# Chunk order of the row sweep, pairing of chunks in the raw quarters, and placement of the high y part on ScalarE

A Trainium2 kernel in raw Bass, reviewed for correctness before it was run.

## The reference

~~~python
import numpy as np
import jax
import jax.numpy as jnp
def _softmax(x, axis=-1):
    return jax.nn.softmax(x, axis=axis)
def _gelu(x):
    return jax.nn.gelu(x, approximate=True)
def _silu(x):
    return jax.nn.silu(x)
def _sigmoid(x):
    return jax.nn.sigmoid(x)
def _layernorm(x, axis=-1, eps=1e-05):
    m = jnp.mean(x, axis=axis, keepdims=True)
    v = jnp.var(x, axis=axis, keepdims=True)
    return (x - m) / jnp.sqrt(v + eps)
def _scatter_add(tgt, idx, src, axis=0):
    return tgt.at[idx].add(src)
def _segment_sum(src, seg, n):
    return jax.ops.segment_sum(src, seg, n)
kernel_name = 'mk_adj_resnorm_d1_adj_r2_5ab0a3'
def setup_inputs(seed: int=0):
    np.random.seed(seed)
    _w = jnp.asarray
    def _rec_inputs():
        import jax
        import jax.numpy as jnp
        _gk = jax.random.key(seed)
        x = -0.0002928 + 1 * jax.random.normal(jax.random.fold_in(_gk, 1), (8192, 256), jnp.float32)
        _a = jax.random.bernoulli(jax.random.fold_in(_gk, 2), 0.00195312, (8192, 8192))
        _a = jnp.logical_or(_a, jnp.swapaxes(_a, -1, -2))
        _a = jnp.logical_or(_a, jnp.eye(8192, dtype=bool))
        _af = _a.astype(jnp.float32)
        _af = _af * jax.random.uniform(jax.random.fold_in(_gk, 3), (8192, 8192), jnp.float32, 0.05, 1)
        adj = _af
        return (x, adj)
    x, adj = _rec_inputs()
    def _L0_gnn_setup():
        import jax, jax.numpy as jnp
        import numpy as np
        EPS = 1e-08
        key = jax.random.key(seed)
        k1, k2, k3, k4 = jax.random.split(key, 4)
        N, IN, OUT = (4096, 256, 256)
        x = jax.random.normal(k1, (N, IN), dtype=jnp.float32)
        adj = jax.random.uniform(k2, (N, N), dtype=jnp.float32)
        W = jax.random.normal(k3, (OUT, IN), dtype=jnp.float32) * (1.0 / np.sqrt(IN))
        b = jax.random.normal(k4, (OUT,), dtype=jnp.float32) * 0.01
        return {'x': x, 'adj': adj, 'W': W, 'b': b}
    _L0_gnn_all = _L0_gnn_setup()
    _L0_gnn_in = {k: v for k, v in _L0_gnn_all.items() if k in ('W', 'b')}
    del _L0_gnn_all
    return {'x': x, 'adj': adj, 'L0_gnn_W': _L0_gnn_in['W'], 'L0_gnn_b': _L0_gnn_in['b']}
def reference(x, adj, L0_gnn_W, L0_gnn_b):
    import jax
    import jax.numpy as jnp
    def _L0_gnn_ref(x, adj, W, b):
        import jax, jax.numpy as jnp
        import numpy as np
        EPS = 1e-08
        deg = adj.sum(axis=1)
        dis = (deg + EPS) ** (-0.5)
        a_norm = dis[:, None] * adj * dis[None, :]
        h = a_norm @ x
        return h @ W.T + b
    x = _layernorm(x + _L0_gnn_ref(x, adj, L0_gnn_W, L0_gnn_b), axis=-1)
    return x
_drawn_inputs = setup_inputs
def setup_inputs(seed=0):
    import zlib
    import numpy as np
    out = dict(_drawn_inputs(seed))
    spreads = {}
    factors = {'L0_gnn_b': 6.272}
    for name, (base, spread) in spreads.items():
        noise = np.random.default_rng([zlib.crc32(name.encode()), seed]).standard_normal(out[name].shape)
        drawn = base * np.exp(spread * noise) if base else spread * noise
        out[name] = jnp.asarray(drawn.astype(out[name].dtype))
    for name, factor in factors.items():
        out[name] = (out[name] * factor).astype(out[name].dtype)
    return out
~~~

## The kernel before

This version passed the check below.

~~~python
import concourse.bass as bass
from concourse import mybir
from concourse.alu_op_type import AluOpType as ALU
from contextlib import ExitStack
F32 = mybir.dt.float32
F32R = mybir.dt.float32r
ACT = mybir.ActivationFunctionType
AX_X = mybir.AxisListType.X
P = 128
N = 8192
D = 256
Q = 32
PANELS = N // P
TILES = 8
CHUNKS = PANELS // TILES
GROUPS = CHUNKS
CW = TILES * P
QUARTERS = 4
QW = N // QUARTERS
ROWGROUPS = P // Q
RING = 3
DEG_EPS = 1e-8
NORM_EPS = 1e-5
FIRST_CHUNKS = TILES * sum(range(GROUPS))
FIRST_PANELS = PANELS - TILES
TURN = CHUNKS + 1
FOLD_AFTER = 0
SPREAD_AFTER, SAVE_AFTER, DEGREES_AFTER, Y_AFTER = 0, 1, 2, 5
def dve_rows(g, k):
    return {0: (4, 4, 4, 4, 2, 1, 0, 0), 2: (4, 4, 4, 0, 0, 0, 0, 0)}.get(k, (0,) * GROUPS)[g]
def sums_before(g, k, idle):
    return TILES * sum(dve_rows(j, k) != idle for j in range(g))
def place_of(c):
    return (c, 0) if c < QUARTERS else (CHUNKS - 1 - c, 1)
def rows_order(g):
    return [c for c in (0, 1, 2, 6, 5, 3, 4) if c < g]
def split_by(g, k):
    return -(-(k + 1) * g // QUARTERS)
def rows_base(g):
    return TILES * sum(range(g))
def cols_base(g):
    return FIRST_CHUNKS + TILES * TURN * g
def ring_slot(t, period):
    return 1 if period > 1 and period % RING == 1 and t == period - 1 else t % RING
def ring_distances():
    periods = [("rows", g, g) for g in range(1, GROUPS)] + [("cols", g, TURN) for g in range(GROUPS // 2)]
    used, n, found = {}, 0, {}
    for sweep, g, period in periods:
        least = [RING] * period
        for _ in range(TILES):
            for t in range(period):
                slot = ring_slot(t, period)
                least[t] = min(least[t], n - used.get(slot, -RING))
                used[slot] = n
                n += 1
        found[sweep, g] = least
    return found
def gnn_kernel(nc, adj_rows, adj_cols, x, x_t, w_t, bias, out, partial):
    x_panels = x.rearrange("(n p) d -> n p d", p=P)
    out_panels = out.rearrange("(n p) d -> n p d", p=P)
    ctx = ExitStack()
    with ctx:
        def sb(name, shape, dt=F32):
            return ctx.enter_context(nc.sbuf_tensor(name, shape, dt))
        def sem(name):
            return ctx.enter_context(nc.semaphore(name))
        raw = sb("raw", [P, QUARTERS, QW])
        tr = sb("tr", [P, 2, CW])
        hi = sb("hi", [P, RING, CW], F32R)
        lo = sb("lo", [P, RING, CW], F32R)
        y = sb("y", [P, PANELS, 2 * D], F32R)
        wt_sb = sb("wt_sb", [P, 2, D])
        xt_sb = sb("xt_sb", [P, 2, P])
        bias_sb = sb("bias_sb", [P, D])
        same_row = sb("same_row", [P, Q])
        minus_half = sb("minus_half", [P, 1])
        ones = sb("ones", [P, 1])
        sums = sb("sums", [P, 2, QUARTERS, ROWGROUPS])
        row_sum = sb("row_sum", [P, ROWGROUPS])
        spread = sb("spread", [P, ROWGROUPS, Q])
        deg_col = sb("deg_col", [P, 1])
        dis = sb("dis", [P, PANELS])
        spill = sb("spill", [P, D])
        raw_more = sb("raw_more", [P, CW])
        res = tr[:, 0, :].rearrange("p (i j d) -> p i j d", i=2, j=2)
        part = tr[:, 1, :].rearrange("p (i j d) -> p i j d", i=2, j=2)
        z = sb("z", [P, 2, D])
        stats = sb("stats", [P, 6])
        mean_var = sb("mean_var", [P, 2])
        var_eps = sb("var_eps", [P, 1])
        rstd = sb("rstd", [P, 1])
        prod = ctx.enter_context(nc.psum_tensor("prod", [P, 2, 2 * D], F32))
        y_ps = ctx.enter_context(nc.psum_tensor("y_ps", [P, 2 * D], F32))
        deg_ps = ctx.enter_context(nc.psum_tensor("deg_ps", [P, 2 * D], F32))
        unused = ctx.enter_context(nc.psum_tensor("unused", [P, ROWGROUPS, QW // ROWGROUPS], F32))
        rows_in = [sem(f"rows_in{k}") for k in range(QUARTERS)]
        cols_in = [sem(f"cols_in{k}") for k in range(TURN)]
        const_in = sem("const_in")
        xt_in = sem("xt_in")
        res_in = sem("res_in")
        consts_made = sem("consts_made")
        act_summed = [sem(f"act_summed{k}") for k in range(QUARTERS)]
        dve_summed = [sem(f"dve_summed{k}") for k in range(QUARTERS)]
        transposed = sem("transposed")
        hi_done = sem("hi_done")
        lo_done = sem("lo_done")
        chunk_used = sem("chunk_used")
        row_sum_done = sem("row_sum_done")
        spread_done = sem("spread_done")
        fold_done = sem("fold_done")
        deg_done = sem("deg_done")
        dis_done = sem("dis_done")
        y_ps_done = sem("y_ps_done")
        y_hi_done = sem("y_hi_done")
        y_done = sem("y_done")
        half_read = sem("half_read")
        prod_read = sem("prod_read")
        spill_out = sem("spill_out")
        res_done = sem("res_done")
        z_done = sem("z_done")
        stats_done = sem("stats_done")
        mean_var_done = sem("mean_var_done")
        var_done = sem("var_done")
        rstd_done = sem("rstd_done")
        out_done = sem("out_done")
        out_stored = [sem(f"out_stored{j}") for j in range(2)]
        block = ctx.enter_context(nc.Block())
        def wait_apart(eng, semaphore, count):
            eng.compute_val(count)
            eng.wait_ge(consts_made, 3 + ROWGROUPS)
            eng.wait_ge(semaphore, count)
        def raw_chunk(slot):
            return raw[:, slot // 2, slot % 2 * CW:(slot % 2 + 1) * CW] if slot < CHUNKS else raw_more[:, :]
        distances = ring_distances()
        def wait_summed(wait, g, q, k):
            if dve_rows(g, k) < ROWGROUPS:
                wait(act_summed[k], sums_before(g, k, ROWGROUPS) + q + 1)
            if dve_rows(g, k) > 0:
                wait(dve_summed[k], sums_before(g, k, 0) + q + 1)
        def turn_chunk(g, t):
            return (0, g + t) if t < CHUNKS - g else (1, t - 1)
        def turn_panels(g, i):
            return g * TILES + i, (GROUPS - 1 - g) * TILES + i
        def res_loads(g, i):
            return (3 * TILES if g > 0 else 0) + max(g - 1, 0) * 4 * TILES + (4 if g > 0 else 3) * (i + 1)
        @block.sync
        def _(sp):
            def load_quarter(p, k):
                sp.dma_start(raw[:, k, :], adj_rows[p, k, :, :]).then_inc(rows_in[k], 16)
            def wait_quarter_used(g, p, q, k):
                wait_summed(lambda semaphore, count: wait_apart(sp, semaphore, count), g, q, k)
                places = [t for t, c in enumerate(rows_order(g)) if place_of(c)[0] == k]
                if places:
                    wait_apart(sp, transposed, rows_base(g) + q * g + places[-1] + 1)
            for k in range(QUARTERS):
                load_quarter(0, k)
            for g in range(GROUPS):
                last = g == GROUPS - 1
                with sp.Fori(0, TILES - 1 if last else TILES) as q:
                    p = g * TILES + q
                    for k in range(QUARTERS):
                        wait_quarter_used(g, p, q, k)
                        load_quarter(p + 1, k)
            def load_chunk(g, i, t):
                j, c = turn_chunk(g, t)
                sp.dma_start(raw_chunk(t), adj_cols[turn_panels(g, i)[j], c, :, :]).then_inc(cols_in[t], 16)
            def load_res(g, i):
                turn = g * TILES + i
                if not isinstance(turn, int) or turn > 0:
                    wait_apart(sp, res_in, 16 * res_loads(g, i - 1))
                if not isinstance(turn, int) or turn > 1:
                    wait_apart(sp, z_done, 2 * turn - 2)
                for j, p in enumerate(turn_panels(g, i)):
                    sp.dma_start(res[:, i % 2, j, :], x_panels[p, :, :]).then_inc(res_in, 16)
                    if g > 0 or j > 0:
                        sp.dma_start(part[:, i % 2, j, :], partial[p, :, :]).then_inc(res_in, 16)
            load_chunk(0, 0, TURN - 1)
            for t in range(CHUNKS):
                if t % 2 == 0:
                    wait_quarter_used(GROUPS - 1, PANELS - 1, TILES - 1, t // 2)
                load_chunk(0, 0, t)
            sp.wait_ge(lo_done, FIRST_CHUNKS)
            sp.wait_ge(spill_out, 16 * FIRST_PANELS)
            load_res(0, 0)
            def load_turn(g, i):
                for t in range(TURN):
                    wait_apart(sp, lo_done, cols_base(g) + (i - 1) * TURN + t + 1)
                    load_chunk(g, i, t)
                    if t == 2:
                        load_res(g, i)
            load_turn(0, 1)
            for g in range(GROUPS // 2):
                with sp.Fori(2 if g == 0 else 0, TILES) as i:
                    load_turn(g, i)
        @block.gpsimd
        def _(pool):
            pool.dma_start(wt_sb[:, :, :], w_t).then_inc(const_in, 16)
            pool.dma_start(bias_sb[:, :], bias).then_inc(const_in, 16)
            pool.dma_start(xt_sb[:, :, :], x_t[0, :, :, :]).then_inc(xt_in, 16)
            pool.memset(minus_half[:, :], -0.5).then_inc(consts_made, 1)
            pool.memset(ones[:, :], 1.0).then_inc(consts_made, 1)
            pool.memset(same_row[:, :], 0.0).then_inc(consts_made, 1)
            for a in range(ROWGROUPS):
                pool.wait_ge(consts_made, 3 + a)
                pool.affine_select(out=same_row[:, :], in_=same_row[:, :], compare_op=ALU.not_equal, fill=1.0,
                                   base=-Q * a, pattern=[[-1, Q]], channel_multiplier=1).then_inc(consts_made, 1)
            def powers(p):
                wait_apart(pool, deg_done, p + 1)
                pool.tensor_tensor(dis[:, bass.ds(p, 1)], deg_col[:, :], minus_half[:, :], ALU.pow)\
                    .then_inc(dis_done, 1)
            def store_partial(p):
                pool.wait_ge(prod_read, p - TILES + 1)
                pool.dma_start(partial[p, :, :], spill[:, :]).then_inc(spill_out, 16)
            def load_xt(p):
                pool.wait_ge(y_ps_done, p)
                pool.dma_start(xt_sb[:, :, :], x_t[p, :, :, :]).then_inc(xt_in, 16)
            with pool.Fori(1, TILES + 1) as p:
                powers(p - 1)
                load_xt(p)
            with pool.Fori(TILES + 1, PANELS) as p:
                powers(p - 1)
                load_xt(p)
                store_partial(p - 1)
            powers(PANELS - 1)
            store_partial(PANELS - 1)
            def add_bias(g, i):
                wait_apart(pool, res_in, 16 * res_loads(g, i))
                for j in range(2):
                    pool.tensor_tensor(res[:, i % 2, j, :], res[:, i % 2, j, :], bias_sb[:, :], ALU.add)\
                        .then_inc(res_done, 1)
            def finish(g, i):
                for j, p in enumerate(turn_panels(g, i)):
                    done = 2 * (g * TILES + i) + j + 1
                    pool.wait_ge(var_done, done)
                    pool.tensor_tensor(rstd[:, :], var_eps[:, :], minus_half[:, :], ALU.pow).then_inc(rstd_done, 1)
                    pool.wait_ge(out_done, done)
                    pool.dma_start(out_panels[p, :, :], z[:, j, :]).then_inc(out_stored[j], 16)
            for g in range(GROUPS // 2):
                with pool.Fori(0, TILES) as i:
                    add_bias(g, i)
                    finish(g, i)
            for j in range(2):
                pool.wait_ge(out_stored[j], 16 * PANELS // 2)
        @block.scalar
        def _(act):
            def sum_quarter(g, q, k):
                p = g * TILES + q
                act.wait_ge(rows_in[k], 16 * (p + 1))
                before = [j for j in range(k) if dve_rows(g, j) < ROWGROUPS]
                if before:
                    act.wait_ge(act_summed[before[-1]], sums_before(g, before[-1], ROWGROUPS) + q + 1)
                elif not isinstance(p, int) or p > 0:
                    act.wait_ge(act_summed[QUARTERS - 1], p)
                for r in range(dve_rows(g, k), ROWGROUPS):
                    ins = act.activation(unused[:, r, :], raw[:, k, r * QW // ROWGROUPS:(r + 1) * QW // ROWGROUPS],
                                         ACT.Copy, accum_out=sums[:, p % 2, k, r:r + 1])
                ins.then_inc(act_summed[k], 1)
            def high_part(src, n, slot, distance):
                used = n - distance + 1
                if not isinstance(used, int) or used > 0:
                    act.wait_ge(chunk_used, used)
                act.activation(hi[:, slot, :], src, ACT.Copy).then_inc(hi_done, 1)
            def y_high(p):
                act.wait_ge(dis_done, p + 1)
                act.wait_ge(y_ps_done, p + 1)
                act.activation(y[:, p, 0:D], y_ps[:, 0:D], ACT.Copy, scale=dis[:, bass.ds(p, 1)])\
                    .then_inc(y_hi_done, 1)
            def rows_panel(g, q):
                p, n0 = g * TILES + q, rows_base(g) + q * g
                if not isinstance(p, int) or p > 1:
                    act.wait_ge(row_sum_done, p - 1)
                for k in range(QUARTERS):
                    if dve_rows(g, k) < ROWGROUPS:
                        sum_quarter(g, q, k)
                    if k == QUARTERS - 1 and (not isinstance(p, int) or p > 0):
                        y_high(p - 1)
                    for c in range(split_by(g, k - 1), split_by(g, k)):
                        act.wait_ge(transposed, n0 + c + 1)
                        high_part(tr[:, c % 2, :], n0 + c, ring_slot(c, g), distances["rows", g][c])
            for g in range(GROUPS):
                peeled = {0: 2, 1: 1}.get(g, 0)
                for q in range(peeled):
                    rows_panel(g, q)
                with act.Fori(peeled, TILES) as q:
                    rows_panel(g, q)
            def cols_turn(g, i):
                for t in range(TURN):
                    act.wait_ge(cols_in[t], 16 * (g * TILES + i + 1))
                    high_part(raw_chunk(t), cols_base(g) + i * TURN + t, ring_slot(t, TURN),
                              distances["cols", g][t])
                    if (g, t) == (0, 1) and isinstance(i, int):
                        y_high(PANELS - 1)
            cols_turn(0, 0)
            for g in range(GROUPS // 2):
                with act.Fori(1 if g == 0 else 0, TILES) as i:
                    cols_turn(g, i)
        @block.vector
        def _(dve):
            dve.wait_ge(consts_made, 3 + ROWGROUPS)
            def transpose(g, n0, c):
                split = n0 + c - 1 if c >= 2 else n0
                if not isinstance(split, int) or split > 0:
                    dve.wait_ge(lo_done, split)
                k, half = place_of(rows_order(g)[c])
                blocks = raw[:, k, :].rearrange("p (r t c) -> p t r c", r=ROWGROUPS, c=Q)
                blocks = blocks[:, half * TILES:(half + 1) * TILES]
                dve.transpose(tr[:, c % 2, :].rearrange("p (t r c) -> p t r c", t=TILES, c=Q), blocks)\
                    .then_inc(transposed, 1)
            def low_part(src, n, slot):
                dve.wait_ge(hi_done, n + 1)
                dve.tensor_tensor(lo[:, slot, :], src, hi[:, slot, :].bitcast(F32), ALU.subtract)\
                    .then_inc(lo_done, 1)
            def sum_quarter(g, p, k):
                rows = dve_rows(g, k)
                dve.wait_ge(rows_in[k], 16 * (p + 1))
                dve.tensor_reduce(sums[:, p % 2, k, 0:rows],
                                  raw[:, k, :].rearrange("p (r c) -> p r c", r=ROWGROUPS)[:, 0:rows, :],
                                  AX_X, ALU.add).then_inc(dve_summed[k], 1)
            def spread_sums(g, q):
                p = g * TILES + q
                for k in range(QUARTERS):
                    wait_summed(dve.wait_ge, g, q, k)
                dve.tensor_reduce(row_sum[:, :], sums[:, p % 2, :, :].rearrange("p k r -> p r k"), AX_X, ALU.add)\
                    .then_inc(row_sum_done, 1)
                dve.wait_ge(row_sum_done, p + 1)
                if not isinstance(p, int) or p > 0:
                    dve.wait_ge(fold_done, p)
                dve.tensor_tensor(spread[:, :, :], same_row[:, None, :].to_broadcast([P, ROWGROUPS, Q]),
                                  row_sum[:, :, None].to_broadcast([P, ROWGROUPS, Q]), ALU.mult)\
                    .then_inc(spread_done, 1)
            def degrees(p):
                dve.wait_ge(fold_done, p + 1)
                if not isinstance(p, int) or p > 0:
                    dve.wait_ge(dis_done, p)
                dve.tensor_scalar(deg_col[:, :], deg_ps[:, 0:1], DEG_EPS, None, ALU.add).then_inc(deg_done, 1)
            def y_low(p):
                dve.wait_ge(y_hi_done, p + 1)
                dve.scalar_tensor_tensor(out=y[:, p, D:2 * D], in0=y_ps[:, 0:D], scalar=dis[:, bass.ds(p, 1)],
                                         in1=y[:, p, 0:D].bitcast(F32), op0=ALU.mult, op1=ALU.subtract)\
                    .then_inc(y_done, 1)
            def save_partial(p, chunks):
                m = p - TILES
                dve.wait_ge(chunk_used, chunks)
                if not isinstance(m, int) or m > 0:
                    dve.wait_ge(spill_out, 16 * m)
                dve.tensor_copy(spill[:, :], prod[:, p % 2, D:2 * D]).then_inc(half_read, 1)
                dve.wait_ge(half_read, m + 1)
                dve.tensor_tensor(spill[:, :], prod[:, p % 2, 0:D], spill[:, :], ALU.add).then_inc(prod_read, 1)
            def rows_panel(g, q, with_last, with_partial):
                p, n0 = g * TILES + q, rows_base(g) + q * g
                before = (g - 1, TILES - 1) if isinstance(q, int) and q == 0 else (g, q - 1)
                def next_transpose(c):
                    dve.wait_ge(rows_in[place_of(rows_order(g)[c])[0]], 16 * (p + 1))
                    transpose(g, n0, c)
                if g > 0:
                    next_transpose(0)
                for c in range(max(g, 1)):
                    last = c >= g - 1
                    if c + 1 < g:
                        next_transpose(c + 1)
                    if g > 0:
                        low_part(tr[:, c % 2, :], n0 + c, ring_slot(c, g))
                    if with_last and c == SPREAD_AFTER:
                        spread_sums(*before)
                    if c == 0 and dve_rows(g, 0) > 0:
                        sum_quarter(g, p, 0)
                    if with_partial and (c == SAVE_AFTER or last and c < SAVE_AFTER):
                        save_partial(p - 1, n0)
                    if with_last and (c == DEGREES_AFTER or last and c < DEGREES_AFTER):
                        degrees(p - 1)
                    if with_last and (c == Y_AFTER or last and c < Y_AFTER):
                        y_low(p - 1)
                    if last and dve_rows(g, 2) > 0:
                        sum_quarter(g, p, 2)
            for g in range(GROUPS):
                peeled = 2 if g <= 1 else 1
                for q in range(peeled):
                    rows_panel(g, q, with_last=g + q > 0, with_partial=g * TILES + q > TILES)
                with dve.Fori(peeled, TILES) as q:
                    rows_panel(g, q, with_last=True, with_partial=g > 0)
            spread_sums(GROUPS - 1, TILES - 1)
            def add_up(g, i, j):
                p, seq = turn_panels(g, i)[j], 2 * (g * TILES + i) + j
                m = FIRST_PANELS + seq
                chunks = cols_base(g) + i * TURN + (CHUNKS - g if j == 0 else TURN)
                ours = part[:, i % 2, j, :]
                dve.wait_ge(chunk_used, chunks)
                dve.wait_ge(res_done, seq + 1)
                if g > 0 or not isinstance(i, int) or i > 0:
                    dve.wait_ge(out_stored[j], 16 * (g * TILES + i))
                if g > 0 or j > 0:
                    dve.tensor_tensor(ours, prod[:, j, D:2 * D], ours, ALU.add).then_inc(half_read, 1)
                else:
                    dve.tensor_copy(ours, prod[:, j, D:2 * D]).then_inc(half_read, 1)
                dve.wait_ge(half_read, m + 1)
                dve.tensor_tensor(ours, prod[:, j, 0:D], ours, ALU.add).then_inc(prod_read, 1)
                dve.wait_ge(prod_read, m + 1)
                dve.scalar_tensor_tensor(out=z[:, j, :], in0=ours, scalar=dis[:, bass.ds(p, 1)],
                                         in1=res[:, i % 2, j, :], op0=ALU.mult, op1=ALU.add).then_inc(z_done, 1)
                wait_apart(dve, z_done, seq + 1)
                dve.bn_stats(stats[:, :], z[:, j, :]).then_inc(stats_done, 1)
                wait_apart(dve, stats_done, seq + 1)
                dve.bn_aggr(mean_var[:, :], stats[:, :]).then_inc(mean_var_done, 1)
                dve.wait_ge(mean_var_done, seq + 1)
                dve.tensor_scalar(var_eps[:, :], mean_var[:, 1:2], NORM_EPS, None, ALU.add).then_inc(var_done, 1)
            def normalise(g, i, j):
                dve.wait_ge(rstd_done, 2 * (g * TILES + i) + j + 1)
                dve.tensor_scalar(z[:, j, :], z[:, j, :], mean_var[:, 0:1], rstd[:, :], ALU.subtract, ALU.mult)\
                    .then_inc(out_done, 1)
            def finish(g, i, t, before):
                for (of_g, of_i), place in ((before, t + TURN), ((g, i), t)):
                    for j in range(2):
                        end = CHUNKS - of_g if j == 0 else TURN
                        if of_i is not None and place == end + 1 + j:
                            add_up(of_g, of_i, j)
                        if of_i is not None and place == end + 2 + j:
                            normalise(of_g, of_i, j)
            def cols_turn(g, i, before):
                for t in range(TURN):
                    low_part(raw_chunk(t), cols_base(g) + i * TURN + t, ring_slot(t, TURN))
                    finish(g, i, t, before)
                    if before[1] is None:
                        if t == 0:
                            degrees(PANELS - 1)
                        if t == 1:
                            save_partial(PANELS - 1, FIRST_CHUNKS)
                        if t == 3:
                            y_low(PANELS - 1)
            for g in range(GROUPS // 2):
                cols_turn(g, 0, (g - 1, TILES - 1) if g > 0 else (0, None))
                if g == 0:
                    cols_turn(0, 1, (0, 0))
                with dve.Fori(2 if g == 0 else 1, TILES) as i:
                    cols_turn(g, i, (g, i - 1))
            for j, step in ((1, add_up), (1, normalise)):
                step(GROUPS // 2 - 1, TILES - 1, j)
        @block.tensor
        def _(pe):
            def fold_sums(p):
                pe.wait_ge(spread_done, p + 1)
                if not isinstance(p, int) or p > 0:
                    pe.wait_ge(deg_done, p)
                pe.matmul(deg_ps[:, 0:1], spread[:, :, :].rearrange("p r c -> p (r c)"), ones[:, :],
                          start=True, stop=True).then_inc(fold_done, 1)
            def x_w(p):
                pe.wait_ge(xt_in, 16 * (p + 1))
                if not isinstance(p, int) or p > 0:
                    pe.wait_ge(y_done, p)
                for h in range(2):
                    ins = pe.matmul(y_ps[:, 0:D], xt_sb[:, h, :], wt_sb[:, h, :], start=h == 0, stop=h == 1)
                ins.then_inc(y_ps_done, 1)
            def multiply(bank, n, slot, c, first, last):
                pe.wait_ge(lo_done, n + 1)
                for t in range(TILES):
                    tile = c * TILES + t
                    cols = slice(t * P, (t + 1) * P)
                    def by_high(stop):
                        return pe.matmul(prod[:, bank, :], hi[:, slot, cols], y[:, tile, :],
                                         start=first and t == 0, stop=stop)
                    def by_low():
                        return pe.matmul(prod[:, bank, D:2 * D], lo[:, slot, cols], y[:, tile, 0:D],
                                         start=False, stop=False)
                    if t < TILES - 1:
                        by_high(False)
                        by_low()
                    else:
                        by_low()
                        by_high(last).then_inc(chunk_used, 1)
            def rows_panel(g, q, with_last):
                p, n0 = g * TILES + q, rows_base(g) + q * g
                m = p - TILES
                if with_last and g <= 1:
                    fold_sums(p - 1)
                    x_w(p - 1)
                if g > 0 and (not isinstance(m, int) or m > 1):
                    pe.wait_ge(prod_read, m - 1)
                for t, c in enumerate(rows_order(g)):
                    if c == g - 1:
                        pe.wait_ge(y_done, TILES * g)
                    multiply(p % 2, n0 + t, ring_slot(t, g), c, t == 0, t == g - 1)
                    if g > 1 and t == FOLD_AFTER:
                        fold_sums(p - 1)
                        x_w(p - 1)
            pe.wait_ge(const_in, 32)
            for g in range(GROUPS):
                peeled = 2 if g <= 1 else 0
                for q in range(peeled):
                    rows_panel(g, q, with_last=g + q > 0)
                with pe.Fori(peeled, TILES) as q:
                    rows_panel(g, q, with_last=True)
            fold_sums(PANELS - 1)
            x_w(PANELS - 1)
            for g in range(GROUPS // 2):
                with pe.Fori(0, TILES) as i:
                    for t in range(TURN):
                        j, c = turn_chunk(g, t)
                        if t in (0, CHUNKS - g):
                            pe.wait_ge(prod_read, FIRST_PANELS + 2 * (g * TILES + i) + j - 1)
                        if c == CHUNKS - 1:
                            pe.wait_ge(y_done, PANELS)
                        multiply(j, cols_base(g) + i * TURN + t, ring_slot(t, TURN), c,
                                 t in (0, CHUNKS - g), c == CHUNKS - 1)
def kernel(x, adj, L0_gnn_W, L0_gnn_b):
    import numpy as _np
    import concourse.bacc as _bacc
    from concourse import mybir as _mybir
    from concourse.bass_utils import run_bass_kernel_spmd as _run
    x, adj, w, b = (_np.asarray(a) for a in (x, adj, L0_gnn_W, L0_gnn_b))
    arrays = {
        "adj_rows": _np.ascontiguousarray(_np.stack([
            adj.reshape(PANELS, ROWGROUPS, Q, CHUNKS, TILES, ROWGROUPS, Q)[:, :, :, chunks]
            for chunks in (slice(0, QUARTERS), slice(CHUNKS - 1, QUARTERS - 1, -1))
        ]).transpose(1, 4, 6, 3, 2, 0, 5, 7)).reshape(PANELS, QUARTERS, P, QW),
        "adj_cols": _np.ascontiguousarray(
            adj.reshape(PANELS, P, CHUNKS, TILES, P).transpose(0, 2, 4, 3, 1)
        ).reshape(PANELS, CHUNKS, P, CW),
        "x": _np.ascontiguousarray(x),
        "x_t": _np.ascontiguousarray(x.reshape(PANELS, P, 2, P).transpose(0, 3, 2, 1)),
        "w_t": _np.ascontiguousarray(w.reshape(D, 2, P).transpose(2, 1, 0)),
        "bias": _np.ascontiguousarray(_np.broadcast_to(b, (P, D))),
    }
    nc = _bacc.Bacc("TRN2", target_bir_lowering=False, num_devices=1)
    f32 = _mybir.dt.float32
    ins = {k: nc.dram_tensor(k, a.shape, f32, kind="ExternalInput").ap() for k, a in arrays.items()}
    out = nc.dram_tensor("out", (N, D), f32, kind="ExternalOutput").ap()
    partial = nc.dram_tensor("partial", (PANELS, P, D), f32).ap()
    gnn_kernel(nc, out=out, partial=partial, **ins)
    r = _run(nc, [arrays], core_ids=[0])
    return r.results[0]["out"]
~~~

## The change

The row sweep now pairs early and late column chunks differently in raw quarters 1 and 3, through `LATE_CHUNKS = (7, 4, 5, 6)`. It also takes the chunks of groups 5 to 7 in an order chosen per group, so that transposes free the quarters roughly in the order in which they are loaded. In groups 0 to 3 ScalarE makes the high part of the previous panel's y one quarter earlier, so that y is ready sooner. The host packing of `adj_rows` follows the new pairing.

~~~diff
--- before.py
+++ after.py
@@ -29,12 +29,13 @@
 def dve_rows(g, k):
     return {0: (4, 4, 4, 4, 2, 1, 0, 0), 2: (4, 4, 4, 0, 0, 0, 0, 0)}.get(k, (0,) * GROUPS)[g]
 def sums_before(g, k, idle):
     return TILES * sum(dve_rows(j, k) != idle for j in range(g))
+LATE_CHUNKS = (7, 4, 5, 6)
 def place_of(c):
-    return (c, 0) if c < QUARTERS else (CHUNKS - 1 - c, 1)
+    return (c, 0) if c < QUARTERS else (LATE_CHUNKS.index(c), 1)
 def rows_order(g):
-    return [c for c in (0, 1, 2, 6, 5, 3, 4) if c < g]
+    return {5: [0, 1, 2, 4, 3], 6: [0, 1, 4, 2, 3, 5], 7: [0, 1, 4, 2, 5, 3, 6]}.get(g, list(range(g)))
 def split_by(g, k):
     return -(-(k + 1) * g // QUARTERS)
 def rows_base(g):
     return TILES * sum(range(g))
@@ -271,9 +272,9 @@
                     act.wait_ge(row_sum_done, p - 1)
                 for k in range(QUARTERS):
                     if dve_rows(g, k) < ROWGROUPS:
                         sum_quarter(g, q, k)
-                    if k == QUARTERS - 1 and (not isinstance(p, int) or p > 0):
+                    if k == (2 if g < 4 else 3) and (not isinstance(p, int) or p > 0):
                         y_high(p - 1)
                     for c in range(split_by(g, k - 1), split_by(g, k)):
                         act.wait_ge(transposed, n0 + c + 1)
                         high_part(tr[:, c % 2, :], n0 + c, ring_slot(c, g), distances["rows", g][c])
@@ -508,9 +509,9 @@
     x, adj, w, b = (_np.asarray(a) for a in (x, adj, L0_gnn_W, L0_gnn_b))
     arrays = {
         "adj_rows": _np.ascontiguousarray(_np.stack([
             adj.reshape(PANELS, ROWGROUPS, Q, CHUNKS, TILES, ROWGROUPS, Q)[:, :, :, chunks]
-            for chunks in (slice(0, QUARTERS), slice(CHUNKS - 1, QUARTERS - 1, -1))
+            for chunks in (list(range(QUARTERS)), list(LATE_CHUNKS))
         ]).transpose(1, 4, 6, 3, 2, 0, 5, 7)).reshape(PANELS, QUARTERS, P, QW),
         "adj_cols": _np.ascontiguousarray(
             adj.reshape(PANELS, P, CHUNKS, TILES, P).transpose(0, 2, 4, 3, 1)
         ).reshape(PANELS, CHUNKS, P, CW),
~~~

## The check

The check is the build for the chip, then a run in the instruction-level simulator with its race detector on. The run must end, and the outputs must be finite and agree with the reference within bounds. The ways it can end:

A. it passes
B. a data race: two accesses to the same memory (SBUF, PSUM or DRAM) that nothing orders, a PSUM bank conflict among them
C. a semaphore race: a wait that different increments can meet, or an increment or clear that is not ordered with a wait and can change what the wait sees
D. deadlock or hang: instructions wait on each other for ever, whether the build finds the cycle, the simulator stops, or the run times out
E. NaN or inf turns up in an output or on the way
F. wrong values: finite, but they differ from the reference by more than the check allows
G. a read of memory that was never written or still holds another tile's data, or an access out of bounds
H. the build refuses the kernel: no space, an operand or instruction that the hardware rules do not allow, or a check of the builder such as low-precision accumulation
I. the chip stops the program with an error

## The review, before the run

**Host layout, safe.** The kernel's `place_of` uses `LATE_CHUNKS.index(c)`, and the packing takes `list(LATE_CHUNKS)` as half 1. A single list index keeps the chunk axis in place, so the stack and transpose have the same shapes as before. Chunk 4 is now at (1,1), 5 at (2,1) and 6 at (3,1) on both sides.

**Chunk orders, safe.** Each list is a permutation of `range(g)`: five, six and seven entries. ScalarE, VectorE and TensorE all count by position, so `n0 + c` and the ring slots are unchanged.

**Quarter reuse, safe.** `wait_quarter_used` takes `places[-1]`, the last position that reads quarter k, from the new order. The sums are waited for as before.

**New diagonal chunk position, safe.** TensorE waits `y_done` of `TILES * g` at `c == g - 1`, which is position 3, 5 and 6 for g = 5, 6, 7.
- For g = 5, position 4 reuses slot 1, free after position 1, so the low part at 4 and then `y_low` can run while TensorE waits at 3.
- For g = 6, position 5 needs position 2 used.
- For g = 7, `y_low` follows position 5, before the held position 6.

**Data hazards of the moved `y_high`, safe.** It still waits on `dis_done` and `y_ps_done`. `y_low` waits on `y_hi_done`, and the next `x_w` waits on `y_done`. No semaphore gains a second producer.

**Order of `y_high` against high parts, the least trusted place.** The condition is now `k == (2 if g < 4 else 3)`, and `y_high(p - 1)` stands before that quarter's `high_part` loop. The dependency chain backwards is:
- `y_high(p - 1)` waits `dis_done >= p`.
- GpSimd's `powers(p - 1)` waits `deg_done >= p`.
- VectorE's `degrees(p - 1)` gives that count. It is placed after the low part at `c == DEGREES_AFTER` (2), or after the last low part when g is smaller.
- That `low_part` waits `hi_done >= n + 1`.

So ScalarE must have issued min(3, g) high parts of panel p before `y_high(p - 1)`. The number issued is `split_by(g, k - 1)`:

| g | needed | old, k = 3 | new |
|---|---|---|---|
| 1 | 1 | 1 | 1 (k = 2) |
| 2 | 2 | 2 | **1** (k = 2) |
| 3 | 3 | 3 | **2** (k = 2) |
| 4 | 3 | 3 | 3 (k = 3) |
| 5 to 7 | 3 | 4, 5, 6 | 4, 5, 6 |

Group 0 has no high parts, and its `degrees(p - 1)` depends on panel p-1's sums and on no high part. Groups 0 and 1 therefore run through.

For g = 2, q = 0, p = 16, `rows_base(2)` is 8. Group 1 left `hi_done` at 8.
- ScalarE at k = 0 issues position 0, so `hi_done` is 9. At k = 1 the range is `range(1, 1)`, which is empty.
- At k = 2, `dve_rows(2, 2)` is 4, so ScalarE takes no sum and goes straight to `y_high(15)`. That waits `dis_done >= 16`. Position 1 stands behind it.
- VectorE finishes low part 0, `spread_sums` and `sum_quarter(2, 16, 0)`. At c = 1 it calls `low_part` with n = 9, which waits `hi_done >= 10`.
- `degrees(15)` stands after this low part, so `deg_done` stays at 15. `powers(15)` never runs and `dis_done` stays at 15.

ScalarE waits for GpSimd, GpSimd waits for VectorE, and VectorE waits for ScalarE. The Trainium skill's "PSUM — Partial Sum Buffer" page says the ScalarE and VectorE queues are strict FIFO, so position 1 cannot pass `y_high`. Nothing else increments `hi_done` or `deg_done`. TensorE can finish `fold_sums(15)` and `x_w(15)`, but this does not help. Group 3 has the same cycle with two parts against three.

**Numerics** are unchanged apart from summation order. The run does not reach an output.

A 2%, B 1%, C 1%, D 94%, E 0.5%, F 0.5%, G 0.5%, H 0.3%, I 0.2%.

Forecast: D.

## The result

The version deadlocked.

~~~text
DeadlockException: Deadlock detected!
simulate(): machine quiescent with 6 timeline(s) still parked — deadlock:
  core 0 I-1739: parked on SemWait { wait: SyncWait { sync_type: semaphore, id: 133, ant_name: Some("dis_done"), wait_mode: sem_ge_reg, wait_value: None, wait_reg: Some("Activation_tmp_1703") }, receive_overhead_ns: 4 }
  core 0 I-3185: parked on SemWait { wait: SyncWait { sync_type: semaphore, id: 126, ant_name: Some("hi_done"), wait_mode: sem_ge_imm, wait_value: Some(10), wait_reg: None }, receive_overhead_ns: 7 }
  core 0 I-3187: parked on DeviceAcquire { device: Engine { engine: DVE, component: WAIT_STAGE }, role: OTHER, parts: DeviceParts { mask: 65535, mode: 0 } }
  core 0 I-5205: parked on SemWait { wait: SyncWait { sync_type: semaphore, id: 136, ant_name: Some("y_done"), wait_mode: sem_ge_imm, wait_value: Some(16), wait_reg: None }, receive_overhead_ns: 12 }
  core 0 I-6703: parked on SemWait { wait: SyncWait { sync_type: semaphore, id: 123, ant_name: Some("dve_summed2"), wait_mode: sem_ge_reg, wait_value: None, wait_reg: Some("SP_tmp_139") }, receive_overhead_ns: 0 }
  core 0 I-6800: parked on SemWait { wait: SyncWait { sync_type: semaphore, id: 132, ant_name: Some("deg_done"), wait_mode: sem_ge_reg, wait_value: None, wait_reg: Some("Pool_Pool___fori_1177_i_snap_1180") }, receive_overhead_ns: 8 }
  Core 0: DVE waits for ACT, ACT waits for PL, PL waits for DVE.
  The program has branches, so an instruction said to be still to come may never run.
  Core 0: DVE is stuck at I-3185 (TensorTensor, kernel.py:312): hi_done (Sem126) is 9 and must be >= 10. ACT I-1697 (Activation, kernel.py:263) adds 1 on each pass of its loop, and ACT is stuck in that loop at I-1739; 71 more instructions would add to it.
  Core 0: ACT is stuck at I-1739 (EventSemaphore, just before kernel.py:267): dis_done (Sem133) is 15 and must be >= 16. PL I-1184 (TensorTensor, kernel.py:210) adds 1 on each pass of its loop, and PL is stuck in that loop at I-6800; 1 more instruction would add to it.
  Core 0: PL is stuck at I-6800 (FusedRegOps, just before kernel.py:210): deg_done (Sem132) is 15 and must be >= 16. DVE I-3193 (TensorScalarPtr, kernel.py:336) would add 1, but comes 5 instructions after I-3185, where DVE is stuck; 12 more instructions would add to it.
  Core 0: PE is stuck at I-5205 (RegisterAlu, just before kernel.py:459): y_done (Sem136) is 15 and must be >= 16. DVE I-3195 (TensorScalarPtr, kernel.py:339) would add 1, but comes 6 instructions after I-3185, where DVE is stuck; 12 more instructions would add to it.
[cut]
~~~

## The repair

A later version passed the same check. Against the failing version:

~~~diff
--- before.py
+++ after.py
@@ -273,11 +273,13 @@
                 for k in range(QUARTERS):
                     if dve_rows(g, k) < ROWGROUPS:
                         sum_quarter(g, q, k)
-                    if k == (2 if g < 4 else 3) and (not isinstance(p, int) or p > 0):
+                    if g >= QUARTERS and k == QUARTERS - 1:
                         y_high(p - 1)
                     for c in range(split_by(g, k - 1), split_by(g, k)):
                         act.wait_ge(transposed, n0 + c + 1)
                         high_part(tr[:, c % 2, :], n0 + c, ring_slot(c, g), distances["rows", g][c])
+                    if g < QUARTERS and k == 2 and (not isinstance(p, int) or p > 0):
+                        y_high(p - 1)
             for g in range(GROUPS):
                 peeled = {0: 2, 1: 1}.get(g, 0)
                 for q in range(peeled):
~~~

## Which parts matter

Each of these was run through the same check:

- only the part of the repair at lines 276 to 276 (from `if k == (2 if g < 4 else 3) and (not isinstance(p, int) or p > 0):`) of the failing version: deadlocked, as before
- only the part of the repair at lines 281 to 281 (from `for g in range(GROUPS):`) of the failing version: failed with a data race ("RaceCondition: Single-core race (core 0) / WRITE(y) without proper synchronization with prior op WRITE(y) which is Activation instruction #13, but this WRITE is only synchronized with Activation instructions through #8. / Prior Instruction I-1467 : ACT Activation wait:S[y_ps_done]>=1 out=[dt.float32r@y_set:[[32768, 128], [1, 256]]] in=[dt.float32@y_ps_set:[[512, 128], [1, 256]], 0, dt.float32@dis_set:[[64, 128], [1, 1]], 0] func=ActivationFunctionType.Copy  update:S[y_hi_done]++1")

## Why

**The fault.** The line `if k == (2 if g < 4 else 3) and (not isinstance(p, int) or p > 0):` puts `y_high(p - 1)` in front of the k = 2 `high_part` loop for groups 0 to 3. In group 2 the high part that VectorE needs before it can form the degrees is issued in that very loop.

**Code order on each engine, panel p = 16 (g = 2, q = 0).** Group 1 left `hi_done` at 8, since `rows_base(2)` is 8.
- ScalarE: `split_by(2, k)` is 1, 1, 2, 2 for k = 0 to 3. Position 0 is issued at k = 0, so `hi_done` is 9, and k = 1 issues none. At k = 2, `y_high(15)` comes first and position 1 after it. `y_high(15)` waits `dis_done` >= 16.
- GpSimd: `powers(15)` would make that increment. It first waits `deg_done` >= 16.
- VectorE: `low_part` of position 1 comes first and waits `hi_done` >= 10. After it come `save_partial(15)`, `degrees(15)` and `y_low(15)`. `degrees(15)` would raise `deg_done` to 16.

So VectorE holds `degrees(15)` behind a wait for ScalarE. ScalarE holds position 1 behind a wait for GpSimd. GpSimd waits for VectorE. These are the tool's numbers: `hi_done` 9 against 10, `dis_done` 15 against 16, `deg_done` 15 against 16.

**Victims.** TensorE stops at `pe.wait_ge(y_done, TILES * g)`, 16 for g = 2, because `y_low(15)` is also behind the stuck `low_part`. The sync engine stops on `dve_summed2`, because `sum_quarter(g, p, 2)` comes later still on VectorE.

**Group 3.** The code has the same cycle there: `split_by(3, 1)` is 2 high parts before `y_high`, while `degrees` follows the third low part. The run stopped earlier, so this was not run. Group 1 issues its only high part at k = 0, and group 0 has none, so both got through.

**The repair.** For `g < QUARTERS` it makes the call after the `high_part` loop of k = 2. `split_by(2, 2)` is 2 and `split_by(3, 2)` is 3, exactly what `degrees` needs. Groups 4 to 7 keep the call before the loop at k = 3, with 3, 4, 5 and 6 high parts already issued. This breaks the cycle itself and does not merely silence the check.

**The two parts are one move, and both are needed.**
- The guard at line 276 alone drops `y_high` for groups 0 to 3. By the code, `y_low(0)` then waits for a `y_hi_done` that never comes. It deadlocked; its message is not shown, so that cycle is a reading of the code.
- The insertion alone leaves the old call, so by the code ScalarE would write the same `y[:, p, 0:D]` twice for panels 0 to 30. It failed with a race between two writes of `y`. The earlier one is a ScalarE Copy that waits `y_ps_done` >= 1; the later instruction is not printed, but a second `y_high` fits.

**Not involved.** `LATE_CHUNKS`, `place_of`, the new `rows_order` and the host packing were left as they were, and the repaired version passed. In group 2 the order `[0, 1]` is the same before and after the change.

**Not settled.** Whether restoring k = 3 for groups 2 and 3 only would pass with the new chunk order was not run.

## On a chip

By the code it would hang on a chip as well, because three in-order instruction streams wait on each other's semaphores and every instruction that has still to add to those counts stands behind one of the three stuck waits. The Trainium skill's "PSUM — Partial Sum Buffer" page says the ScalarE, VectorE and GpSimd queues are strict FIFO, so no later high part can pass the stuck wait. No chip run is shown.

## The review in hindsight

The review was right. The deciding step was walking back from the moved call: `y_high` needs `dis_done`, which needs `deg_done`, which needs `degrees`, which stands behind `low_part`, which needs `hi_done`. It then compared the high parts issued before the call with the number needed, group by group, instead of checking only that the waits of `y_high` itself were unchanged.

The table row "| 2 | 2 | 2 | **1** (k = 2) |" and the trace at p = 16 gave the counts in the tool's message: `hi_done` 9 against 10, and `dis_done` and `deg_done` at 15 against 16. The remark that TensorE could finish `fold_sums(15)` and `x_w(15)` agrees with where TensorE was parked, one wait later.

The items it closed as safe (packing, orders, quarter reuse) stayed in the version that passed. Its claim about group 3 follows from the code, but no run reached it.

## What to carry to other kernels

When an instruction with a wait moves earlier in one engine's stream, follow each of its waits back through the other engines until the chain returns to the moving engine or ends. Then count what that engine has issued before the new place against what the chain needs, once per loop group, because a formula such as `split_by` can suffice for one group and fall short for the next. Two places in the same trip, before or after an inner loop, can differ by exactly the one increment that is missing. Apply a move as a removal and an insertion together: here each half alone failed in its own way.
